# A change to a kernel

A Trainium2 kernel in Tile. Each change is traced through the code before it is run; then its result is given, and at the end why.

## The inputs

From the reference program:

~~~python
kernel_name = 'mk_gnn_preln_d1_gnn_r8_46fd88'
~~~

The reference program's inputs, by name, type and shape:

~~~text
x: float32 [12500, 160]
src: int32 [412500]
dst: int32 [412500]
edge_attr_10: float32 [412500, 10]
edge_attr_4: float32 [412500, 4]
node_vec1: float32 [12500, 1]
L0_gnn_W_si0: float32 [64, 64]
L0_gnn_W_si1: float32 [32, 32]
L0_gnn_W_l1_0: float32 [64, 64]
L0_gnn_W_l1_1: float32 [32, 32]
L0_gnn_W_l2_00: float32 [64, 64]
L0_gnn_W_l2_10: float32 [32, 64]
L0_gnn_W_l2_01: float32 [64, 32]
L0_gnn_W_l2_11: float32 [32, 32]
L0_gnn_W_fc1: float32 [10, 100]
L0_gnn_W_fc2: float32 [100, 192]
~~~

## The kernel

This version passes the check below. Lines that stand in the diff are not repeated here, as marked.

~~~python
import math
from contextlib import ExitStack
import concourse.bass as bass
import concourse.tile as tile
from concourse import mybir
from concourse.bass import ds, ts
from concourse._compat import with_exitstack
F32 = mybir.dt.float32
F32R = mybir.dt.float32r
I32 = mybir.dt.int32
AF = mybir.ActivationFunctionType
OP = mybir.AluOpType
AX = mybir.AxisListType
PSUM = bass.MemoryType.PSUM
# ... lines 15 to 179 stand in the diff
        ng = min(CG, G - g0)
# ... lines 181 to 203 stand in the diff
        nc.vector.scalar_tensor_tensor(m1[:, :nt], rel[:, :nt], float(NW - 1), m0[:, :nt],
# ... lines 205 to 361 stand in the diff
        np.asarray(v) for v in (x, src, dst, edge_attr_10, edge_attr_4, node_vec1))
# ... lines 363 to 371 stand in the diff
        o[E:] = v[-1]
        return o
# ... lines 374 to 387 stand in the diff
    import numpy as _np
    import concourse.bacc as _bacc
    import concourse.tile as _tile
    from concourse import mybir as _mybir
    from concourse.bass_utils import run_bass_kernel_spmd as _run
    laid = layout(*(inputs[n] for n in ("x", "src", "dst", "edge_attr_10", "edge_attr_4", "node_vec1")))
    laid += [_np.ascontiguousarray(inputs[n]) for n in _WEIGHTS]
    nc = _bacc.Bacc("TRN2", target_bir_lowering=False, num_devices=1)
    arrays, args = {}, []
# ... lines 397 to 403 stand in the diff
    r = _run(nc, [arrays], core_ids=[0])
    return r.results[0]["out_0_dram"]
~~~

## The check

Each version is built for the chip and then run in the instruction-level simulator with its race detector on. The run must end, and the outputs must be finite and agree with the reference within bounds. A version can fail by a data race, a semaphore race, a deadlock, NaN or inf, wrong values, a read of memory that it has not written, or a refusal by the build. The simulator fills memory that was never written with NaN and refuses most reads of bytes that still belong to an earlier tile. Tile gives a tile its slot at its first write; tiles of one tag take their slots in the order in which the code first writes them, while other ready work may be reordered; a deadlock over slots is found when the kernel is built.

## Change 1, to the kernel above

~~~diff
--- before.py
+++ after.py
@@ -15,165 +15,70 @@
 DRAM = bass.MemoryType.DRAM
 P = 128
 TG = 6
-TW = 3
-NW = 16
-WG = TG // TW
+NW = 32
 CG = 12
 LB = 4
 EG = TG * P
+H = EG // 2
 EPS = 1e-5
+BIG = float(2 ** 22)
+def plan(N, G):
+    NB = -(-N // P)
+    RG = min(RAW_GROUPS, G // 8)
+    raw, order, is_raw = list(range(RG)), [], []
+    for i, g in enumerate(range(RG, G)):
+        order.append(g)
+        is_raw.append(False)
+        if raw and i >= RAW_STEP and i % RAW_STEP == 0:
+            order.append(raw.pop(0))
+            is_raw.append(True)
+    order += raw
+    is_raw += [True] * len(raw)
+    batches = [list(range(i, min(i + LB, G))) for i in range(0, G, LB)]
+    where = {order[s]: b for b, ss in enumerate(batches) for s in ss}
+    last = []
+    for g in range(G):
+        last.append(max(where[g], last[-1] if last else 0))
+    emit, written, lims = {}, {}, {}
+    for b in range(NB):
+        node = (b + 1) * P + MARGIN
+        g = min(G - 1, -(-node * G // N)) if node < N else G - 1
+        k = max(where[q] for q in range(max(0, (b * P - MARGIN) * G // N), g + 1))
+        emit.setdefault(k, []).append(b)
+        written[b] = k
+    for k, ss in enumerate(batches):
+        done = sorted(b for b in range(NB) if written[b] < k)
+        for s in ss:
+            at = order[s] * N // G
+            lo = max([(b + 1) * P for b in done if b * P + P // 2 <= at], default=0)
+            hi = min([b * P for b in done if b * P + P // 2 > at], default=NB * P + NW)
+            lims[s] = (lo, hi - NW)
+    return order, is_raw, batches, emit, lims
+RAW_GROUPS = 12
+RAW_STEP = 16
+MARGIN = 160
 @with_exitstack
-def gnn_layer(ctx: ExitStack, tc: tile.TileContext, x, src, dst, dfirst, ea10, ea4, na,
+def gnn_layer(ctx: ExitStack, tc: tile.TileContext, xa, src, rawsrc, dst, dfirst, lims, ea10, ea4,
               w_si0, w_si1, w_l1_0, w_l1_1, w_00, w_10, w_01, w_11, w_fc1, w_fc2, out):
     nc = tc.nc
-    N = x.shape[0]
-    T = src.shape[1]
-    G = T // TG
+    N = xa.shape[0]
+    G = src.shape[1] // TG
     NB = -(-N // P)
     NCOL = NB * P + NW
     NCH = -(-G // CG)
+    _, is_raw, batches, emit, _ = plan(N, G)
+    raw_at = [s for s in range(G) if is_raw[s]]
+    RG = len(raw_at)
     const = ctx.enter_context(tc.tile_pool(name="const", bufs=1))
     dram = ctx.enter_context(tc.tile_pool(name="dram", bufs=1, space=DRAM))
     table = dram.tile([N, 160], F32, name="table")
-    def iota_f(shape, pattern, mult, name):
-        ti = const.tile(shape, I32, name=name + "_i")
-        nc.gpsimd.iota(ti, pattern=pattern, base=0, channel_multiplier=mult)
-        tf = const.tile(shape, F32, name=name)
-        nc.vector.tensor_copy(tf, ti)
-        return tf
-    diff = iota_f([P, P], [[1, P]], -1, "diff")
-    ident = const.tile([P, P], F32, name="ident")
-    nc.vector.tensor_scalar(ident, diff, 0.0, None, op0=OP.is_equal)
-    iota16 = iota_f([P, NW], [[1, NW]], 0, "iota16")
-    perm = const.tile([96, 32, 3], F32, name="perm")
-    nc.vector.tensor_copy(perm, ident[0:96, 0:96].rearrange("p (d w) -> p w d", d=3))
-    wld = const.tile([P, 8, 192], F32, name="wld")
-    nc.vector.memset(wld, 0.0)
-    wla = const.tile([64, 64], F32, name="wla")
-    wlb = const.tile([96, 96], F32, name="wlb")
-    wsa = const.tile([64, 64], F32, name="wsa")
-    wsb = const.tile([96, 96], F32, name="wsb")
-    wa1 = const.tile([P, 64], F32, name="wa1")
-    wa2 = const.tile([P, 64], F32, name="wa2")
-    wb1 = const.tile([P, 96], F32, name="wb1")
-    wbd = const.tile([64, 3, 96], F32, name="wbd")
-    w2 = const.tile([100, 192], F32, name="w2")
-    for t_ in (wlb, wsb, wa1, wb1, wbd):
-        nc.vector.memset(t_, 0.0)
-    cl2 = 0.5 * 0.25 / math.sqrt(96.0)
-    cl3 = cl2 / math.sqrt(3.0)
-    c2 = math.sqrt(2.0) / (math.sqrt(10.0) * 10.0)
-    slot = [0]
-    def wload(dst_ap, w, rows, off, scale):
-        k, n = w.shape
-        i = slot[0] % 8
-        slot[0] += 1
-        nc.scalar.dma_start(wld[off:off + k, i, 0:n], w)
-        nc.vector.tensor_scalar(dst_ap, wld[off:off + k, i, 0:n], scale, None, op0=OP.mult)
-    wload(wla, w_l1_0, 64, 0, 1.0 / 8.0)
-    for d in range(3):
-        wload(wlb[32 * d:32 * d + 32, 32 * d:32 * d + 32], w_l1_1, 32, 32 * d, 1.0 / math.sqrt(32.0))
-    wload(w2, w_fc2, 100, 0, c2)
-    wload(wsa, w_si0, 64, 0, 1.0 / 8.0)
-    for d in range(3):
-        wload(wsb[32 * d:32 * d + 32, 32 * d:32 * d + 32], w_si1, 32, 32 * d, 1.0 / math.sqrt(32.0))
-        wload(wb1[32 * d:32 * d + 32, 32 * d:32 * d + 32], w_11, 32, 32 * d, cl2)
-        wload(wbd[:, d, 32 * d:32 * d + 32], w_01, 64, 0, cl2)
-    wload(wa1[96:128], w_10, 32, 96, cl3)
-    wload(wa2[0:32], w_10, 32, 0, cl3)
-    wload(wa2[32:64], w_10, 32, 32, cl3)
-    wload(wa2[64:128], w_00, 64, 64, cl2)
-    w1f = const.tile([10, 100], F32, name="w1f")
-    nc.scalar.dma_start(w1f, w_fc1)
-    w1h = const.tile([10, 100], F32R, name="w1h")
-    w1l = const.tile([10, 100], F32R, name="w1l")
-    nc.scalar.copy(w1h, w1f)
-    nc.vector.tensor_tensor(w1l, w1f, w1h.bitcast(F32), op=OP.subtract)
-    w1s = const.tile([40, 100], F32R, name="w1s")
-    for r in range(4):
-        nc.scalar.dma_start(w1s[10 * r:10 * r + 10].bitcast(F32), (w1h if r < 2 else w1l).bitcast(F32))
-    at = const.tile([P, NB], F32, name="at")
-    nc.scalar.dma_start(at, na)
+    selfi = dram.tile([N, 160], F32, name="selfi")
+    spill = dram.tile([max(RG, 1), P, TG, 161], F32, name="spill")
     acca = const.tile([64, NCOL], F32, name="acca")
     accb = const.tile([96, NCOL], F32, name="accb")
-    nc.gpsimd.memset(acca[:, NB * P:], 0.0)
-    nc.gpsimd.memset(accb[:, NB * P:], 0.0)
     cntp = const.tile([P, G], F32, name="cntp")
-    def blocks(b0, nb):
-        full = min(b0 + nb, N // P) - b0
-        if full > 0:
-            yield b0, full, P
-        if b0 + nb > N // P and N % P:
-            yield N // P, 1, N % P
-    CB = 7
-    with tc.tile_pool(name="np", bufs=3) as np_, tc.tile_pool(name="npp", bufs=2, space=PSUM) as npp:
-        for b0 in range(0, NB, CB):
-            nb = min(CB, NB - b0)
-            xt = np_.tile([P, CB, 160], F32, name="xt")
-            for bb, n_, rows in blocks(b0, nb):
-                if rows < P:
-                    nc.vector.memset(xt[:, bb - b0, :], 0.0)
-                nc.sync.dma_start(
-                    xt[:rows, bb - b0:bb - b0 + n_, :],
-                    x[bb * P:bb * P + (n_ - 1) * P + rows, :].rearrange("(b p) c -> p b c", p=rows))
-            st = np_.tile([P, CB, 6], F32, name="st")
-            mv = np_.tile([P, CB, 2], F32, name="mv")
-            for i in range(nb):
-                nc.vector.bn_stats(st[:, i, :], xt[:, i, :])
-                nc.vector.bn_aggr(mv[:, i, :], st[:, i, :])
-            ve = np_.tile([P, CB], F32, name="ve")
-            sd = np_.tile([P, CB], F32, name="sd")
-            r0 = np_.tile([P, CB], F32, name="r0")
-            q = np_.tile([P, CB], F32, name="q")
-            nc.vector.tensor_scalar(ve[:, :nb], mv[:, :nb, 1], EPS, None, op0=OP.add)
-            nc.scalar.activation(sd[:, :nb], ve[:, :nb], AF.Sqrt)
-            nc.vector.reciprocal(r0[:, :nb], sd[:, :nb])
-            nc.vector.tensor_tensor(q[:, :nb], r0[:, :nb], r0[:, :nb], op=OP.mult)
-            nc.vector.tensor_tensor(q[:, :nb], q[:, :nb], ve[:, :nb], op=OP.mult)
-            nc.vector.tensor_scalar(q[:, :nb], q[:, :nb], -0.5, 1.5, op0=OP.mult, op1=OP.add)
-            nc.vector.tensor_tensor(r0[:, :nb], r0[:, :nb], q[:, :nb], op=OP.mult)
-            xn = np_.tile([P, CB, 160], F32, name="xn")
-            for i in range(nb):
-                nc.gpsimd.tensor_scalar(xn[:, i, 0:64], xt[:, i, 0:64], mv[:, i, 0:1], r0[:, i:i + 1],
-                                        op0=OP.subtract, op1=OP.mult)
-                nc.vector.tensor_scalar(xn[:, i, 64:160].rearrange("p (d u) -> p d u", d=3),
-                                        xt[:, i, 64:160].rearrange("p (u d) -> p d u", d=3),
-                                        mv[:, i, 0:1], r0[:, i:i + 1], op0=OP.subtract, op1=OP.mult)
-            for q0 in range(0, nb, 4):
-                qn = min(4, nb - q0)
-                pa = npp.tile([64, 4, P], F32, name="pa")
-                pb = npp.tile([96, 4, P], F32, name="pb")
-                for i in range(qn):
-                    nc.tensor.transpose(pa[:, i, :], xn[:, q0 + i, 0:64], ident)
-                    nc.tensor.transpose(pb[:, i, :], xn[:, q0 + i, 64:160], ident)
-                c0 = (b0 + q0) * P
-                nc.scalar.activation(acca[:, c0:c0 + qn * P].rearrange("p (b c) -> p b c", b=qn),
-                                     pa[:, :qn, :], AF.Relu)
-                nc.scalar.activation(accb[:, c0:c0 + qn * P].rearrange("p (b c) -> p b c", b=qn),
-                                     pb[:, :qn, :], AF.Relu)
-            yo = np_.tile([P, CB, 160], F32, name="yo")
-            for q0 in range(0, nb, 3):
-                qn = min(3, nb - q0)
-                py = npp.tile([P, 3, 160], F32, name="py")
-                for i in range(qn):
-                    cs = ts(b0 + q0 + i, P)
-                    nc.tensor.matmul(py[:, i, 0:64], acca[:, cs], wla, start=True, stop=True)
-                    nc.tensor.matmul(py[:, i, 64:160], accb[:, cs], wlb, start=True, stop=True)
-                nc.vector.tensor_tensor(
-                    yo[:, q0:q0 + qn, :], py[:, :qn, :],
-                    at[:, b0 + q0:b0 + q0 + qn].unsqueeze(2).to_broadcast([P, qn, 160]), op=OP.mult)
-            for bb, n_, rows in blocks(b0, nb):
-                nc.sync.dma_start(
-                    table[bb * P:bb * P + (n_ - 1) * P + rows, :].rearrange("(b p) c -> p b c", p=rows),
-                    yo[:rows, bb - b0:bb - b0 + n_, :])
     chunk = ctx.enter_context(tc.tile_pool(name="chunk", bufs=2))
     yp = ctx.enter_context(tc.tile_pool(name="yp", bufs=5))
-    wk = ctx.enter_context(tc.tile_pool(name="wk", bufs=2))
-    xp = ctx.enter_context(tc.tile_pool(name="xp", bufs=3))
-    ps_h = ctx.enter_context(tc.tile_pool(name="ps_h", bufs=2, space=PSUM))
-    ps_w = ctx.enter_context(tc.tile_pool(name="ps_w", bufs=2, space=PSUM))
-    ps_g = ctx.enter_context(tc.tile_pool(name="ps_g", bufs=2, space=PSUM))
-    ps_l = ctx.enter_context(tc.tile_pool(name="ps_l", bufs=2, space=PSUM))
     chunks = {}
     def load_chunk(c):
         g0 = c * CG
@@ -181,23 +86,26 @@
         nt = ng * TG
         sc = chunk.tile([P, CG * TG], I32, name="sc")
         dc = chunk.tile([P, CG * TG], I32, name="dc")
-        fc = chunk.tile([P, CG * WG], I32, name="fc")
+        fc = chunk.tile([P, CG], I32, name="fc")
         ec = chunk.tile([P, CG * TG, 4], F32, name="ec")
         raw = chunk.tile([10 * CG, EG], F32, name="raw")
         hi = chunk.tile([10 * CG, EG], F32R, name="hi")
-        lo = chunk.tile([10 * CG, EG], F32R, name="lo")
         rel = chunk.tile([P, CG * TG], F32, name="rel")
         nc.sync.dma_start(sc[:, :nt], src[:, g0 * TG:g0 * TG + nt])
         nc.sync.dma_start(raw, ea10[c * 10 * CG:(c + 1) * 10 * CG, :])
         nc.sync.dma_start(dc[:, :nt], dst[:, g0 * TG:g0 * TG + nt])
-        nc.sync.dma_start(fc[:, :ng * WG], dfirst[0:1, g0 * WG:(g0 + ng) * WG].partition_broadcast(P))
+        nc.sync.dma_start(fc[:, :ng], dfirst[0:1, g0:g0 + ng].partition_broadcast(P))
         nc.sync.dma_start(ec[:, :nt, :], ea4[:, g0 * TG:g0 * TG + nt, :])
+        chunks[c] = (sc, ec, rel, fc, hi, dc, raw)
+    def prep_chunk(c):
+        sc, ec, rel, fc, hi, dc, raw = chunks[c]
+        g0 = c * CG
+        ng = min(CG, G - g0)
+        nt = ng * TG
         nc.scalar.copy(hi, raw)
-        nc.vector.tensor_tensor(lo, raw, hi.bitcast(F32), op=OP.subtract)
-        nw = ng * WG
-        nc.vector.tensor_tensor(rel[:, :nt].rearrange("p (w t) -> p w t", t=TW),
-                                dc[:, :nt].rearrange("p (w t) -> p w t", t=TW),
-                                fc[:, :nw].unsqueeze(2).to_broadcast([P, nw, TW]), op=OP.subtract)
+        nc.vector.tensor_tensor(rel[:, :nt].rearrange("p (g t) -> p g t", t=TG),
+                                dc[:, :nt].rearrange("p (g t) -> p g t", t=TG),
+                                fc[:, :ng].unsqueeze(2).to_broadcast([P, ng, TG]), op=OP.subtract)
         m0 = chunk.tile([P, CG * TG], F32, name="m0")
         m1 = chunk.tile([P, CG * TG], F32, name="m1")
         nc.vector.tensor_scalar(m0[:, :nt], rel[:, :nt], 0.0, None, op0=OP.is_lt)
@@ -205,157 +113,391 @@
                                        op0=OP.is_gt, op1=OP.add)
         nc.vector.tensor_reduce(cntp[:, g0:g0 + ng], m1[:, :nt].rearrange("p (g t) -> p g t", t=TG),
                                 axis=AX.X, op=OP.add)
-        chunks[c] = (sc, ec, rel, fc, hi, lo)
+        nc.vector.tensor_tensor(raw.bitcast(F32R), raw, hi.bitcast(F32), op=OP.subtract)
+    firsts = const.tile([1, G], I32, name="firsts")
+    nc.scalar.dma_start(firsts, dfirst)
     state = {}
-    def gather(g):
-        sc = chunks[g // CG][0]
-        j = (g % CG) * TG
-        yt = yp.tile([P, TG, 160], F32, name="yt")
+    def gather(sc, j, source, cols):
+        yt = yp.tile([P, TG, 161], F32, name="yt")
         for k in range(TG):
             nc.gpsimd.indirect_dma_start(
-                out=yt[:, k, :], out_offset=None, in_=table,
+                out=yt[:, k, 0:cols], out_offset=None, in_=source,
                 in_offset=bass.IndirectOffsetOnAxis(ap=sc[:, j + k:j + k + 1], axis=0))
-        state["y", g] = yt
-    def radial(g):
-        hi, lo = chunks[g // CG][4:6]
-        i = (g % CG) * 10
-        r = wk.tile([40, EG], F32R, name="r")
-        for q in range(4):
-            nc.sync.dma_start(r[10 * q:10 * q + 10].bitcast(F32),
-                              (lo if q % 2 else hi)[i:i + 10].bitcast(F32))
-        ht = wk.tile([100, EG], F32, name="ht")
-        H = EG // 2
-        for hf in range(2):
+        return yt
+    if RG:
+        rs = const.tile([P, RG * TG], I32, name="rs")
+        nc.sync.dma_start(rs, rawsrc)
+    load_chunk(0)
+    def iota_f(shape, pattern, mult, name):
+        ti = const.tile(shape, I32, name=name + "_i")
+        nc.gpsimd.iota(ti, pattern=pattern, base=0, channel_multiplier=mult)
+        tf = const.tile(shape, F32, name=name)
+        nc.vector.tensor_copy(tf, ti)
+        return tf
+    iotaw = iota_f([P, NW], [[1, NW]], 0, "iotaw")
+    ident = iota_f([P, P], [[1, P]], -1, "ident")
+    nc.vector.tensor_scalar(ident, ident, 0.0, None, op0=OP.is_equal)
+    ones = const.tile([P, P], F32, name="ones")
+    nc.vector.memset(ones, 1.0)
+    perm = const.tile([96, 96], F32, name="perm")
+    nc.vector.tensor_copy(perm.rearrange("p (w d) -> p w d", d=3),
+                          ident[0:96, 0:96].rearrange("p (d w) -> p w d", d=3))
+    wna = const.tile([64, 2, 64], F32, name="wna")
+    wnb = const.tile([96, 2, 96], F32, name="wnb")
+    wa1 = const.tile([P, 64], F32, name="wa1")
+    wa2 = const.tile([64, 64], F32, name="wa2")
+    wb1 = const.tile([96, 96], F32, name="wb1")
+    wbd = const.tile([P, 3, 96], F32, name="wbd")
+    w2 = const.tile([100, 192], F32, name="w2")
+    w1f = const.tile([10, 100], F32, name="w1f")
+    w1h = const.tile([10, 100], F32R, name="w1h")
+    w1l = const.tile([10, 100], F32R, name="w1l")
+    w1s = const.tile([40, 100], F32R, name="w1s")
+    for t_ in (wnb, wb1, wbd):
+        nc.vector.memset(t_, 0.0)
+    cl2 = 0.5 * 0.25 / math.sqrt(96.0)
+    cl3 = cl2 / math.sqrt(3.0)
+    c2 = math.sqrt(2.0) / (math.sqrt(10.0) * 10.0)
+    cv = 1.0 / math.sqrt(32.0)
+    with tc.tile_pool(name="wld", bufs=1) as wp:
+        wld = wp.tile([P, 4, 192], F32, name="wld")
+        def wload(slot, w, off):
+            k, n = w.shape
+            nc.scalar.dma_start(wld[off:off + k, slot, 0:n], w)
+        def wput(dst_ap, slot, off, k, n, scale):
+            nc.vector.tensor_scalar(dst_ap, wld[off:off + k, slot, 0:n], scale, None, op0=OP.mult)
+        wl2 = wp.tile([P, 6, 64], F32, name="wl2")
+        nc.scalar.dma_start(wl2[0:64, 0, :], w_l1_0)
+        nc.scalar.dma_start(wl2[0:64, 1, :], w_si0)
+        for d in range(3):
+            nc.scalar.dma_start(wl2[32 * d:32 * d + 32, 2, 0:32], w_l1_1)
+            nc.scalar.dma_start(wl2[32 * d:32 * d + 32, 3, 0:32], w_si1)
+        nc.vector.tensor_scalar(wna, wl2[0:64, 0:2, :], 1.0 / 8.0, None, op0=OP.mult)
+        for d in range(3):
+            r = slice(32 * d, 32 * d + 32)
+            nc.vector.tensor_scalar(wnb[r, 0, r], wl2[r, 2, 0:32], cv, None, op0=OP.mult)
+            nc.vector.tensor_scalar(wnb[r, 1, :].rearrange("p (w d) -> p d w", d=3)[:, d, :],
+                                    wl2[r, 3, 0:32], cv, None, op0=OP.mult)
+        wload(0, w_fc2, 0)
+        wput(w2, 0, 0, 100, 192, c2)
+        for d in range(3):
+            wload(1, w_11, 32 * d)
+        wload(1, w_10, 96)
+        for d in range(3):
+            r = slice(32 * d, 32 * d + 32)
+            wput(wb1[r, r], 1, 32 * d, 32, 32, cl2)
+        wput(wa1[96:128, :], 1, 96, 32, 64, cl3)
+        wload(2, w_00, 0)
+        wput(wa2, 2, 0, 64, 64, cl2)
+        wload(2, w_01, 64)
+        for d in range(3):
+            wput(wbd[64:128, d, 32 * d:32 * d + 32], 2, 64, 64, 32, cl2)
+        nc.scalar.dma_start(w1f, w_fc1)
+        nc.scalar.copy(w1h, w1f)
+        nc.vector.tensor_tensor(w1l, w1f, w1h.bitcast(F32), op=OP.subtract)
+        for r in range(4):
+            nc.scalar.dma_start(w1s[10 * r:10 * r + 10].bitcast(F32), (w1h if r < 2 else w1l).bitcast(F32))
+    def blocks(b0, nb):
+        full = min(b0 + nb, N // P) - b0
+        if full > 0:
+            yield b0, full, P
+        if b0 + nb > N // P and N % P:
+            yield N // P, 1, N % P
+    def rows_of(ap, bb, n_, rows):
+        return ap[bb * P:bb * P + (n_ - 1) * P + rows, :].rearrange("(b p) c -> p b c", p=rows)
+    def normed(pool, xt, nb, cap):
+        st = pool.tile([P, cap, 6], F32, name="st")
+        mv = pool.tile([P, cap, 2], F32, name="mv")
+        for i in range(nb):
+            nc.vector.bn_stats(st[:, i, :], xt[:, i, 0:160])
+            nc.vector.bn_aggr(mv[:, i, :], st[:, i, :])
+        ve = pool.tile([P, cap], F32, name="ve")
+        r0 = pool.tile([P, cap], F32, name="r0")
+        q = pool.tile([P, cap], F32, name="q")
+        nc.vector.tensor_scalar(ve[:, :nb], mv[:, :nb, 1], EPS, None, op0=OP.add)
+        nc.scalar.activation(q[:, :nb], ve[:, :nb], AF.Sqrt)
+        nc.vector.reciprocal(r0[:, :nb], q[:, :nb])
+        nc.vector.tensor_tensor(q[:, :nb], r0[:, :nb], r0[:, :nb], op=OP.mult)
+        nc.vector.tensor_tensor(q[:, :nb], q[:, :nb], ve[:, :nb], op=OP.mult)
+        nc.vector.tensor_scalar(q[:, :nb], q[:, :nb], -0.5, 1.5, op0=OP.mult, op1=OP.add)
+        nc.vector.tensor_tensor(r0[:, :nb], r0[:, :nb], q[:, :nb], op=OP.mult)
+        xn = pool.tile([P, cap, 160], F32, name="xn")
+        for i in range(nb):
+            nc.vector.tensor_scalar(xn[:, i, 0:64], xt[:, i, 0:64], mv[:, i, 0:1], r0[:, i:i + 1],
+                                    op0=OP.subtract, op1=OP.mult)
+            nc.vector.tensor_scalar(xn[:, i, 64:160].rearrange("p (d u) -> p d u", d=3),
+                                    xt[:, i, 64:160].rearrange("p (u d) -> p d u", d=3),
+                                    mv[:, i, 0:1], r0[:, i:i + 1], op0=OP.subtract, op1=OP.mult)
+        return xn
+    def transposed(pool, pa_, pb_, xn, q0, qn):
+        ha = pool.tile([64, 4, P], F32, name="ha")
+        hb = pool.tile([96, 4, P], F32, name="hb")
+        pa, pb = pa_(), pb_()
+        for i in range(qn):
+            nc.tensor.transpose(pa[:, i, :], xn[:, q0 + i, 0:64], ident)
+        nc.scalar.activation(ha[:, :qn, :], pa[:, :qn, :], AF.Relu)
+        for i in range(qn):
+            nc.tensor.transpose(pb[:, i, :], xn[:, q0 + i, 64:160], ident)
+        nc.scalar.activation(hb[:, :qn, :], pb[:, :qn, :], AF.Relu)
+        return ha, hb
+    CB = 7
+    with tc.tile_pool(name="np", bufs=2) as np_, tc.tile_pool(name="npp", bufs=2, space=PSUM) as npp:
+        zt = np_.tile([96, 512], F32, name="zt", bufs=1)
+        nc.vector.memset(zt, 0.0)
+        for i in range(RG):
+            yt = gather(rs, i * TG, xa, 161)
+            nc.sync.dma_start(spill[i], yt)
+        for b0 in range(0, NB, CB):
+            nb = min(CB, NB - b0)
+            xt = np_.tile([P, CB, 161], F32, name="xt", bufs=3)
+            for bb, n_, rows in blocks(b0, nb):
+                if rows < P:
+                    nc.vector.memset(xt[:, bb - b0, :], 0.0)
+                nc.sync.dma_start(xt[:rows, bb - b0:bb - b0 + n_, :], rows_of(xa, bb, n_, rows))
+            xn = normed(np_, xt, nb, CB)
+            yo = np_.tile([P, 2, CB, 160], F32, name="yo")
+            for q0 in range(0, nb, 4):
+                qn = min(4, nb - q0)
+                ha, hb = transposed(np_, lambda: npp.tile([64, 4, P], F32, name="pa"),
+                                    lambda: npp.tile([96, 4, P], F32, name="pb"), xn, q0, qn)
+                for i in range(qn):
+                    py = npp.tile([P, 2, 160], F32, name="py", bufs=3)
+                    nc.tensor.matmul(py[:, :, 0:64], ha[:, i, :], wna, start=True, stop=True)
+                    nc.tensor.matmul(py[:, :, 64:160], hb[:, i, :], wnb, start=True, stop=True)
+                    nc.scalar.activation(yo[:, :, q0 + i, :], py, AF.Copy,
+                                         scale=xt[:, q0 + i, 160:161])
+            for bb, n_, rows in blocks(b0, nb):
+                nc.sync.dma_start(rows_of(table, bb, n_, rows), yo[:rows, 0, bb - b0:bb - b0 + n_, :])
+                nc.sync.dma_start(rows_of(selfi, bb, n_, rows), yo[:rows, 1, bb - b0:bb - b0 + n_, :])
+        for c0 in range(0, NCOL, 512):
+            c1 = min(c0 + 512, NCOL)
+            nc.scalar.dma_start(acca[:, c0:c1], zt[0:64, :c1 - c0])
+            nc.scalar.dma_start(accb[:, c0:c1], zt[:, :c1 - c0])
+    def onehot(oh, relc, eac):
+        nc.vector.tensor_tensor(oh[:, :, 0, :], iotaw.unsqueeze(1).to_broadcast([P, TG, NW]),
+                                relc.unsqueeze(2).to_broadcast([P, TG, NW]), op=OP.is_equal)
+        nc.vector.tensor_tensor(oh[:, :, 1:5, :], oh[:, :, 0:1, :].to_broadcast([P, TG, 4, NW]),
+                                eac.unsqueeze(3).to_broadcast([P, TG, 4, NW]), op=OP.mult)
+    def dots(tm, qt, yt, eac):
+        nc.vector.tensor_tensor(tm, yt[:, :, 64:160].rearrange("p t (d u) -> p t d u", d=3),
+                                eac[:, :, 1:4].unsqueeze(3).to_broadcast([P, TG, 3, 32]), op=OP.mult)
+        nc.vector.tensor_tensor(qt, tm[:, :, 0, :], tm[:, :, 1, :], op=OP.add)
+        nc.vector.tensor_tensor(qt, qt, tm[:, :, 2, :], op=OP.add)
+    def weights(pw, ht, i):
+        for k in range(2):
+            nc.tensor.matmul(pw[:, k, :], ht[:, (2 * i + k) * P:(2 * i + k + 1) * P], w2, start=True, stop=True)
+    def product(pt, pw, yt, qt, i):
+        ks = slice(2 * i, 2 * i + 2)
+        nc.vector.tensor_tensor(
+            pt[:, :, 0:96].rearrange("p t (d u) -> p t d u", d=3),
+            pw[:, :, 128:160].unsqueeze(2).to_broadcast([P, 2, 3, 32]),
+            yt[:, ks, 64:160].rearrange("p t (d u) -> p t d u", d=3), op=OP.mult)
+        nc.vector.tensor_tensor(pt[:, :, 96:128], pw[:, :, 160:192], qt[:, ks, :], op=OP.mult)
+        nc.vector.tensor_tensor(
+            pt[:, :, 128:256].rearrange("p t (k u) -> p t k u", k=2),
+            pw[:, :, 0:128].rearrange("p t (k u) -> p t k u", k=2),
+            yt[:, ks, 0:64].unsqueeze(2).to_broadcast([P, 2, 2, 64]), op=OP.mult)
+    def aggregate(pg, pt, oh, t, k):
+        o = oh[:, t, :, :].rearrange("p j n -> p (j n)")
+        nc.tensor.matmul(pg[:, 0:2 * NW], pt[:, k, 0:128], o[:, 0:2 * NW], start=(t == 0), stop=False)
+        nc.tensor.matmul(pg[:, 2 * NW:6 * NW], pt[:, k, 128:256], o[:, NW:5 * NW], start=False, stop=(t == TG - 1))
+    def pick(x1, x2, pg, s):
+        nc.scalar.copy(x1[0:96, s, :], pg[0:96, NW:2 * NW])
+        nc.scalar.copy(x1[96:128, s, :], pg[96:128, 0:NW])
+        nc.scalar.copy(x2[0:64, 0, s, :], pg[0:64, 2 * NW:3 * NW])
+        nc.scalar.copy(x2[64:128, :, s, :], pg[64:128, 3 * NW:6 * NW].rearrange("p (d n) -> p d n", d=3))
+    def linear(pl, x1, x2, nw):
+        c = nw * NW
+        f = lambda t_: t_.rearrange("p w n -> p (w n)")
+        nc.tensor.matmul(pl[0:64, 0, 0:c], wa1[96:128, :], f(x1[96:128, 0:nw, :]), start=True, stop=False)
+        nc.tensor.matmul(pl[0:64, 0, 0:c], wa2, f(x2[0:64, 0, 0:nw, :]), start=False, stop=True)
+        nc.tensor.matmul(pl[:, 1, 0:c], wb1, f(x1[0:96, 0:nw, :]), start=True, stop=False)
+        for d in range(3):
+            nc.tensor.matmul(pl[:, 1, 0:c], wbd[64:128, d, :], f(x2[64:128, d, 0:nw, :]), start=False, stop=(d == 2))
+    def accumulate(pl, base, i):
+        sa = acca[:, ds(base, NW)]
+        sb = accb[:, ds(base, NW)]
+        nc.vector.tensor_tensor(sa, pl[0:64, 0, i * NW:(i + 1) * NW], sa, op=OP.add)
+        nc.vector.tensor_tensor(sb, pl[:, 1, i * NW:(i + 1) * NW], sb, op=OP.add)
+    with ExitStack() as es:
+        wk = es.enter_context(tc.tile_pool(name="wk", bufs=2))
+        rw = es.enter_context(tc.tile_pool(name="rw", bufs=1))
+        ps_h = es.enter_context(tc.tile_pool(name="ps_h", bufs=2, space=PSUM))
+        ps_w = es.enter_context(tc.tile_pool(name="ps_w", bufs=2, space=PSUM))
+        ps_g = es.enter_context(tc.tile_pool(name="ps_g", bufs=2, space=PSUM))
+        ps_l = es.enter_context(tc.tile_pool(name="ps_l", bufs=1, space=PSUM))
+        ps_m = es.enter_context(tc.tile_pool(name="ps_m", bufs=1, space=PSUM))
+        def edge_slices(g):
+            j = (g % CG) * TG
+            c = chunks[g // CG]
+            return c[2][:, j:j + TG], c[1][:, j:j + TG, :]
+        def radial_in(g):
+            hi, raw = chunks[g // CG][4], chunks[g // CG][6]
+            i = (g % CG) * 10
+            r = wk.tile([40, EG], F32R, name="r")
+            for q in range(4):
+                nc.sync.dma_start(r[10 * q:10 * q + 10].bitcast(F32),
+                                  (raw if q % 2 else hi.bitcast(F32))[i:i + 10])
+            state["r", g] = r
+        def radial(g, hf):
+            r = state["r", g]
+            if hf == 0:
+                state["h", g] = wk.tile([100, EG], F32, name="ht")
+            ht = state["h", g]
             ph = ps_h.tile([100, H], F32, name="ph")
             nc.tensor.matmul(ph, w1s, r[:, hf * H:(hf + 1) * H], start=True, stop=True)
             nc.scalar.activation(ht[:, hf * H:(hf + 1) * H], ph, AF.Relu)
-        state["h", g] = ht
-    def product(pt, pw, yt, k0):
-        nc.vector.tensor_tensor(
-            pt[:, :, 192:320].rearrange("p t (k u) -> p t k u", k=2),
-            pw[:, :, 0:128].rearrange("p t (k u) -> p t k u", k=2),
-            yt[:, k0:k0 + 2, 0:64].unsqueeze(2).to_broadcast([P, 2, 2, 64]), op=OP.mult)
-        for q in range(2):
-            nc.vector.tensor_tensor(
-                pt[:, :, 96 * q:96 * q + 96].rearrange("p t (d u) -> p t d u", d=3),
-                pw[:, :, 128 + 32 * q:160 + 32 * q].unsqueeze(2).to_broadcast([P, 2, 3, 32]),
-                yt[:, k0:k0 + 2, 64:160].rearrange("p t (d u) -> p t d u", d=3), op=OP.mult)
-    def onehot(pool, relc, eac):
-        eq = pool.tile([P, TG, NW], F32, name="eq")
-        nc.vector.tensor_tensor(eq, iota16.unsqueeze(1).to_broadcast([P, TG, NW]),
-                                relc.unsqueeze(2).to_broadcast([P, TG, NW]), op=OP.is_equal)
-        oh = pool.tile([P, TG, 4, NW], F32, name="oh")
-        nc.vector.tensor_tensor(oh, eq.unsqueeze(2).to_broadcast([P, TG, 4, NW]),
-                                eac.unsqueeze(3).to_broadcast([P, TG, 4, NW]), op=OP.mult)
-        return oh
-    def aggregate(pg, w, pt, kk, oh, k, first, last):
-        o = oh[:, k, :, :].rearrange("p j n -> p (j n)")
-        nc.tensor.matmul(pg[:, w, 0:2 * NW], pt[:, kk, 0:128], o[:, 0:2 * NW], start=first, stop=False)
-        nc.tensor.matmul(pg[0:64, w, 6 * NW:9 * NW], pt[:, kk, 256:320], o[:, NW:4 * NW], start=False, stop=False)
-        nc.tensor.matmul(pg[:, w, 2 * NW:6 * NW], pt[:, kk, 128:256], o, start=False, stop=last)
-    def pick(pg, nw, x1, x2, x3, w0):
-        s = slice(w0, w0 + nw)
-        nc.scalar.copy(x1[0:96, s, :], pg[0:96, 0:nw, 0:NW])
-        nc.scalar.copy(x1[96:128, s, :], pg[96:128, 0:nw, NW:2 * NW])
-        nc.scalar.copy(x2[0:32, s, :], pg[0:32, 0:nw, 4 * NW:5 * NW])
-        nc.scalar.copy(x2[32:64, s, :], pg[32:64, 0:nw, 5 * NW:6 * NW])
-        nc.scalar.copy(x2[64:128, s, :], pg[64:128, 0:nw, 2 * NW:3 * NW])
-        nc.scalar.copy(x3[:, :, s, :].rearrange("p d w n -> p w d n"),
-                       pg[0:64, 0:nw, 6 * NW:9 * NW].rearrange("p w (d n) -> p w d n", d=3))
-    def linear(pl, x1, x2, x3, nw):
-        c = nw * NW
-        f = lambda t_: t_.rearrange("p w n -> p (w n)")
-        nc.tensor.matmul(pl[0:64, 0, 0:c], wa1, f(x1[:, 0:nw, :]), start=True, stop=False)
-        nc.tensor.matmul(pl[0:64, 0, 0:c], wa2, f(x2[:, 0:nw, :]), start=False, stop=True)
-        nc.tensor.matmul(pl[:, 1, 0:c], wb1, f(x1[:, 0:nw, :]), start=True, stop=False)
-        for d in range(3):
-            nc.tensor.matmul(pl[:, 1, 0:c], wbd[:, d, :], f(x3[:, d, 0:nw, :]), start=False, stop=(d == 2))
-    def edges(g):
-        sc, ec, rel, fc, hi, lo = chunks[g // CG]
-        j = (g % CG) * TG
-        yt = state.pop(("y", g))
-        ht = state.pop(("h", g))
-        oh = onehot(wk, rel[:, j:j + TG], ec[:, j:j + TG, :])
-        pg = ps_g.tile([P, WG, 9 * NW], F32, name="pg")
-        for k0 in range(0, TG, 2):
+        def group_onehot(g):
+            state["o", g] = wk.tile([P, TG, 5, NW], F32, name="oh")
+            onehot(state["o", g], *edge_slices(g))
+        def group_dots(g):
+            tm = wk.tile([P, TG, 3, 32], F32, name="tm", bufs=1)
+            state["q", g] = wk.tile([P, TG, 32], F32, name="qt")
+            dots(tm, state["q", g], state["y", g], edge_slices(g)[1])
+        def group_product(g, i):
             pw = ps_w.tile([P, 2, 192], F32, name="pw")
+            weights(pw, state["h", g], i)
+            pt = wk.tile([P, 2, 256], F32, name="pt", bufs=3)
+            product(pt, pw, state["y", g], state["q", g], i)
+            state["p", g, i] = pt
+        def group_aggregate(g, i):
+            if i == 0:
+                state["g", g] = ps_g.tile([P, 6 * NW], F32, name="pg")
+            pt = state.pop(("p", g, i))
             for k in range(2):
-                nc.tensor.matmul(pw[:, k, :], ht[:, (k0 + k) * P:(k0 + k + 1) * P], w2, start=True, stop=True)
-            pt = wk.tile([P, 2, 320], F32, name="pt", bufs=3)
-            product(pt, pw, yt, k0)
-            for k in range(2):
-                kt = k0 + k
-                aggregate(pg, kt // TW, pt, k, oh, kt, kt == 0, kt == TG - 1)
-        b = g // LB
-        if g % LB == 0:
-            state["x", b] = (xp.tile([P, LB * WG, NW], F32, name="x1"),
-                             xp.tile([P, LB * WG, NW], F32, name="x2"),
-                             xp.tile([64, 3, LB * WG, NW], F32, name="x3"))
-        pick(pg, WG, *state["x", b], (g % LB) * WG)
-    def finish(b):
-        x1, x2, x3 = state.pop(("x", b))
-        g0 = b * LB
-        nw = min(LB, G - g0) * WG
-        pl = ps_l.tile([96, 2, LB * WG * NW], F32, name="pl")
-        linear(pl, x1, x2, x3, nw)
-        fc = chunks[g0 // CG][3]
-        w0 = (g0 % CG) * WG
-        _, bases = nc.values_load_multi_w_load_instructions(
-            fc[0:1, w0:w0 + nw], engines=[mybir.EngineType.DVE], min_val=0, max_val=N - 1,
-            skip_runtime_bounds_check_because="destinations are node indices below N")
-        for i in range(nw):
-            sa = acca[:, ds(bases[i], NW)]
-            sb = accb[:, ds(bases[i], NW)]
-            nc.vector.tensor_tensor(sa, pl[0:64, 0, i * NW:(i + 1) * NW], sa, op=OP.add)
-            nc.vector.tensor_tensor(sb, pl[:, 1, i * NW:(i + 1) * NW], sb, op=OP.add)
-    def self_interaction(c0):
-        c1 = min(c0 + 512, NB * P)
-        for acc, w in ((acca, wsa), (accb, wsb)):
-            pp = ps_l.tile([96, 512], F32, name="pl")
-            m = acc.shape[0]
-            nc.tensor.matmul(pp[:m, :c1 - c0], w, acc[:, c0:c1], start=True, stop=True)
-            nc.scalar.copy(acc[:, c0:c1], pp[:m, :c1 - c0])
-    si = list(range(0, NB * P, 512))
-    load_chunk(0)
-    ready = []
-    for s in range(G + 2):
-        if s % CG == 2 and s // CG + 1 < NCH:
-            load_chunk(s // CG + 1)
-        if s < G:
-            gather(s)
-            radial(s)
-        if 0 <= s - 1 < G:
-            if si:
-                self_interaction(si.pop(0))
-            g = s - 1
-            edges(g)
-            if g % LB == LB - 1 or g == G - 1:
-                ready.append(g // LB)
-        if s >= G:
-            while si:
-                self_interaction(si.pop(0))
-        while ready and not si:
-            finish(ready.pop(0))
-    for b0 in range(0, NB, 3):
-        nb = min(3, NB - b0)
-        xt = wk.tile([P, 3, 160], F32, name="xf")
-        for bb, n_, rows in blocks(b0, nb):
-            nc.sync.dma_start(
-                xt[:rows, bb - b0:bb - b0 + n_, :],
-                x[bb * P:bb * P + (n_ - 1) * P + rows, :].rearrange("(b p) c -> p b c", p=rows))
-        po = ps_w.tile([P, 3, 160], F32, name="pw")
-        for i in range(nb):
-            nc.tensor.matmul(po[:, i, 0:64], acca[:, ts(b0 + i, P)], ident[0:64, 0:64], start=True, stop=True)
-            nc.tensor.matmul(po[:, i, 64:160], accb[:, ts(b0 + i, P)],
-                             perm.rearrange("p w d -> p (w d)"), start=True, stop=True)
-        ot = wk.tile([P, 3, 160], F32, name="of")
-        for bb, n_, rows in blocks(b0, nb):
-            for i in range(bb - b0, bb - b0 + n_):
-                nc.vector.scalar_tensor_tensor(ot[:rows, i, :], po[:rows, i, :], at[:rows, b0 + i:b0 + i + 1],
-                                               xt[:rows, i, :], op0=OP.mult, op1=OP.add)
-            nc.sync.dma_start(
-                out[bb * P:bb * P + (n_ - 1) * P + rows, :].rearrange("(b p) c -> p b c", p=rows),
-                ot[:rows, bb - b0:bb - b0 + n_, :])
+                aggregate(state["g", g], pt, state["o", g], 2 * i + k, k)
+        def group_pick(g, b, s):
+            if s == 0:
+                state["x", b] = (wk.tile([P, LB, NW], F32, name="x1"), wk.tile([P, 3, LB, NW], F32, name="x2"))
+            pick(*state["x", b], state.pop(("g", g)), s)
+            for k in ("y", "h", "q", "o", "r"):
+                state.pop((k, g))
+        def batch_finish(b):
+            x1, x2 = state.pop(("x", b))
+            ss = batches[b]
+            nb = len(ss)
+            pl = ps_l.tile([96, 2, LB * NW], F32, name="pl")
+            linear(pl, x1, x2, nb)
+            _, bases = nc.values_load_multi_w_load_instructions(
+                firsts[0:1, ss[0]:ss[0] + nb], engines=[mybir.EngineType.DVE], min_val=0, max_val=N - 1,
+                skip_runtime_bounds_check_because="destinations are node indices below N")
+            for i in range(nb):
+                accumulate(pl, bases[i], i)
+        def raw_load(s):
+            rr = rw.tile([P, TG, 161], F32, name="rr")
+            nc.sync.dma_start(rr, spill[raw_at.index(s)])
+            state["rr", s] = rr
+        def raw_norm(s, k):
+            state["rn", s, k] = normed(rw, state["rr", s][:, 2 * k:2 * k + 2, :], 2, 2)
+        def raw_turn(s, k):
+            xn = state.pop(("rn", s, k))
+            ha = rw.tile([64, 2, P], F32, name="ha")
+            hb = rw.tile([96, 2, P], F32, name="hb")
+            pm = ps_m.tile([96, 2, 2, P], F32, name="pm")
+            for i in range(2):
+                nc.tensor.transpose(pm[0:64, 0, i, :], xn[:, i, 0:64], ident)
+                nc.tensor.transpose(pm[:, 1, i, :], xn[:, i, 64:160], ident)
+            nc.scalar.activation(ha, pm[0:64, 0, :, :], AF.Relu)
+            nc.scalar.activation(hb, pm[:, 1, :, :], AF.Relu)
+            state["rh", s, k] = ha, hb
+        def raw_linear(s, k):
+            ha, hb = state.pop(("rh", s, k))
+            py = ps_m.tile([P, 2, 160], F32, name="pm")
+            for i in range(2):
+                nc.tensor.matmul(py[:, i, 0:64], ha[:, i, :], wna[:, 0, :], start=True, stop=True)
+                nc.tensor.matmul(py[:, i, 64:160], hb[:, i, :], wnb[:, 0, :], start=True, stop=True)
+            ks = slice(2 * k, 2 * k + 2)
+            nc.vector.tensor_tensor(state["y", s][:, ks, 0:160], py,
+                                    state["rr", s][:, ks, 160:161].to_broadcast([P, 2, 160]), op=OP.mult)
+            if k == 2:
+                state.pop(("rr", s))
+        def rows_for(s):
+            if s >= G:
+                return
+            if is_raw[s]:
+                state["y", s] = yp.tile([P, TG, 161], F32, name="yt")
+            else:
+                state["y", s] = gather(chunks[s // CG][0], (s % CG) * TG, table, 160)
+        def raw_step(s, i):
+            if s + 3 < G and is_raw[s + 3]:
+                raw_norm(s + 3, i)
+            if s + 2 < G and is_raw[s + 2]:
+                raw_turn(s + 2, i)
+                if i:
+                    raw_linear(s + 2, i - 1)
+            if s + 1 < G and is_raw[s + 1] and i == 0:
+                raw_linear(s + 1, 2)
+        def load_out(b):
+            rows = min(P, N - b * P)
+            xo = wk.tile([P, 161], F32, name="xo")
+            so = wk.tile([P, 160], F32, name="so")
+            nc.sync.dma_start(xo[:rows], xa[b * P:b * P + rows, :])
+            nc.sync.dma_start(so[:rows], selfi[b * P:b * P + rows, :])
+            return b, rows, xo, so
+        def write_out(b, rows, xo, so):
+            po = ps_m.tile([P, 160], F32, name="pm")
+            nc.tensor.matmul(po[:, 0:64], acca[:, ts(b, P)], ident[0:64, 0:64], start=True, stop=True)
+            nc.tensor.matmul(po[:, 64:160], accb[:, ts(b, P)], perm, start=True, stop=True)
+            ot = wk.tile([P, 160], F32, name="ot")
+            nc.vector.scalar_tensor_tensor(ot[:rows], po[:rows], xo[:rows, 160:161], xo[:rows, 0:160],
+                                           op0=OP.mult, op1=OP.add)
+            nc.vector.tensor_tensor(ot[:rows], ot[:rows], so[:rows], op=OP.add)
+            nc.sync.dma_start(out[b * P:b * P + rows, :], ot[:rows])
+        YL = 3
+        with tc.manual_schedule():
+            prep_chunk(0)
+            if NCH > 1:
+                load_chunk(1)
+            for s in range(YL):
+                rows_for(s)
+            for s in range(min(2, G)):
+                radial_in(s)
+            radial(0, 0)
+            radial(0, 1)
+            group_onehot(0)
+            group_dots(0)
+            group_product(0, 0)
+            closing, waiting, loaded = [], [], []
+            for s in range(G):
+                m, c = s % CG, s // CG
+                if m == 2 and c >= 1 and c + 1 < NCH:
+                    load_chunk(c + 1)
+                if m == 5 and c + 1 < NCH:
+                    prep_chunk(c + 1)
+                rows_for(s + YL)
+                if s + 4 < G and is_raw[s + 4]:
+                    raw_load(s + 4)
+                if s + 2 < G:
+                    radial_in(s + 2)
+                for i in range(3):
+                    if s + 1 < G:
+                        if i < 2:
+                            radial(s + 1, i)
+                        if i == 1:
+                            group_onehot(s + 1)
+                        if i == 2:
+                            group_dots(s + 1)
+                    nx = (s, i + 1) if i < 2 else (s + 1, 0)
+                    if nx[0] < G:
+                        group_product(*nx)
+                    group_aggregate(s, i)
+                    raw_step(s, i)
+                    if i == 1 and closing:
+                        batch_finish(closing[0])
+                        waiting += emit.get(closing.pop(0), [])
+                    if i == 2 and loaded:
+                        write_out(*loaded.pop(0))
+                    if i == 2 and waiting and not loaded:
+                        loaded.append(load_out(waiting.pop(0)))
+                group_pick(s, s // LB, s % LB)
+                if s % LB == LB - 1 or s == G - 1:
+                    closing.append(s // LB)
+            for b in closing:
+                batch_finish(b)
+                waiting += emit.get(b, [])
+            for b in waiting:
+                loaded.append(load_out(b))
+                write_out(*loaded.pop(0))
 def layout(x, src, dst, edge_attr_10, edge_attr_4, node_vec1):
     import numpy as np
     x, src, dst, edge_attr_10, edge_attr_4, node_vec1 = (
@@ -363,9 +505,7 @@
     N, E = x.shape[0], src.shape[0]
     G = -(-E // EG)
     Ep = G * EG
-    T = G * TG
     NCH = -(-G // CG)
-    NB = -(-N // P)
     def pad1(v):
         o = np.empty((Ep,), np.int32)
         o[:E] = v
@@ -374,14 +514,20 @@
     sp, dp = pad1(src), pad1(dst)
     e4 = np.zeros((Ep, 4), np.float32)
     e4[:E] = edge_attr_4
-    e10 = np.zeros((NCH * CG * EG, 10), np.float32)
+    e10 = np.zeros((Ep, 10), np.float32)
     e10[:E] = edge_attr_10
-    av = np.zeros((NB * P, 1), np.float32)
-    av[:N] = node_vec1
+    order, is_raw, _, _, lims = plan(N, G)
+    o = np.asarray(order)
+    tiles = lambda v: v.reshape((G, TG, P) + v.shape[1:])
     c = np.ascontiguousarray
-    return [c(x), c(sp.reshape(T, P).T), c(dp.reshape(T, P).T), c(dp[::TW * P].reshape(1, -1)),
-            c(e10.reshape(NCH * CG, EG, 10).transpose(0, 2, 1).reshape(NCH * CG * 10, EG)),
-            c(e4.reshape(T, P, 4).transpose(1, 0, 2)), c(av.reshape(NB, P).T)]
+    cols = lambda v: c(np.moveaxis(v, 2, 0).reshape((P, -1) + v.shape[3:]))
+    st = tiles(sp)[o]
+    rawst = st[[s for s in range(G) if is_raw[s]] or [0]]
+    g10 = np.zeros((NCH * CG, 10, EG), np.float32)
+    g10[:G] = e10.reshape(G, EG, 10)[o].transpose(0, 2, 1)
+    lim = np.asarray([[lims[s][q] for s in range(G)] for q in range(2)], np.float32).reshape(1, 2, G)
+    return [c(np.concatenate([x, node_vec1], axis=1)), cols(st), cols(rawst), cols(tiles(dp)[o]),
+            c(dp[::EG][o].reshape(1, G)), lim, c(g10.reshape(NCH * CG * 10, EG)), cols(tiles(e4)[o])]
 _WEIGHTS = ["L0_gnn_W_si0", "L0_gnn_W_si1", "L0_gnn_W_l1_0", "L0_gnn_W_l1_1", "L0_gnn_W_l2_00",
             "L0_gnn_W_l2_10", "L0_gnn_W_l2_01", "L0_gnn_W_l2_11", "L0_gnn_W_fc1", "L0_gnn_W_fc2"]
 def kernel(**inputs):
@@ -397,7 +543,7 @@
     for i, a in enumerate(laid):
         arrays[f"in_{i}_dram"] = a
         args.append(nc.dram_tensor(f"in_{i}_dram", a.shape, _mybir.dt.from_np(a.dtype), kind="ExternalInput").ap())
-    shape = laid[0].shape
+    shape = (laid[0].shape[0], 160)
     args.append(nc.dram_tensor("out_0_dram", shape, F32, kind="ExternalOutput").ap())
     with _tile.TileContext(nc) as tc:
         gnn_layer(tc, *args)
~~~

### Trace

1. Hunks in order.
- Constants: `NW` 16→32, one window per group of 6 tiles. `plan` is added, with `RAW_GROUPS = 12`, `RAW_STEP = 16`.
- Setup: DRAM tiles `table`, `selfi`, `spill`; new weights `wna`, `wnb`, `wa1`, `wa2`, `wb1`, `wbd`; PSUM pool `npp`.
- Chunks: `load_chunk` is split from `prep_chunk`; the low part is written in place over `raw`.
- Main part: pools `wk` (2), `rw` (1), `ps_h/w/g` (2 each), `ps_l`, `ps_m` (1 each); raw groups through `raw_load`, `raw_norm`, `raw_turn`, `raw_linear`; output through `load_out`/`write_out`; all under `tc.manual_schedule()`.
- Host: `layout` permutes groups by `order` and passes `xa` with 161 columns.

2. PSUM room. The node phase has `pa` 2, `pb` 2 and `py` 3, which is 7 banks. The main phase has `ph` [100,384] ×2, `pw` [P,2,192] ×2, `pg` [P,192] ×2, `pl` 1 and `pm` 1, which is 8 banks. Each tile is at most 2 KiB (`pm` is 2·2·128·4 = 2048 B). It fits.

3. Does the new column packing still pair weights with attributes? `oh` plane 0 is the bare one-hot and planes 1:5 are the attributes. `pg[:, 0:2*NW]` gets `pt` 0:128 against planes 0 and 1. `x1[0:96]` takes `NW:2*NW` (attribute 0) for `w_11`. `x1[96:128]` takes `0:NW`, with `qt` already holding the dot product, for `w_10`. `pg[:, 2*NW:6*NW]` rows 0:64 at attribute 0 go to `w_00`, and rows 64:128 at attributes 1..3 go to `w_01`. The scales `cl2` and `cl3` agree with the old ones.

4. Accumulation bits: could `start=False` at t = 0 read stale sums? The Trainium skill's PSUM page says the first flagged matmul clears the whole bank over its quadrants. `pt[:, k, 0:128]` covers all four quadrants and runs first, so the second matmul overwrites its disjoint columns. `pl` uses row tiles 96, then 0, then the full array, then 64. For its two 64-row tiles no fault is shown there.

5. Unwritten bytes: `wa1` is written only at 96:128, and `linear` reads `wa1[96:128, :]`. `wbd` is memset. `yt` column 160 is unwritten after a table gather, but `product` and `dots` read only 0:160. `acca`/`accb` are filled from `zt` in pieces up to `NCOL`. The spill reads 161 columns that the `xa` gather wrote. `lims` is passed and unused. Nothing opens here.

6. Ordinary slots in the loop at step s. `yt`: s..s+3 live, 5 slots. `r`: s+1 and s+2 live. `ht`: s and s+1. `pt`: (s,i+1) is written before (s,i) is consumed, 2 of 3. `x1/x2`: batch b is consumed at i == 1 of the next group, before that group's pick. `chunk`: chunk 2 is loaded at s = 14, after group 11 was last used. These all close.

7. Raw groups, by hand. For any G ≥ 8, RG = min(12, G//8) ≥ 1, so at least one raw position exists. Call it R. With a long list the first is R = 17 (16 satisfies `i >= RAW_STEP and i % RAW_STEP == 0`, after 17 ordinary groups). Step 13 loads `rr`. Step 14 runs `raw_norm(17, 0)`, `(17, 1)`, `(17, 2)`. Step 15 runs turn 0 at i=0; turn 1 then linear 0 at i=1; turn 2 then linear 1 at i=2. Step 16 runs linear 2.

8. Can three `xn` live in one slot? `normed(rw, ...)` allocates `pool.tile([P, cap, 160], F32, name="xn")` from `rw`, `bufs=1`. `xn(17,1)` is written at step 14, i=1. The readers of `xn(17,0)` are the transposes of `raw_turn(17, 0)` at step 15. In written order the vector engine waits there for a later PE instruction, and that PE instruction follows matmuls needing later `pt` products from the vector engine. That is a cycle if the manual schedule keeps the written order. If transposes could be hoisted, this one might dissolve, so a firmer case is sought.

9. `ha`, `hb` and `pm`, one slot each. The tag order of `pm` at step 15 is turn 0, turn 1 (i=1), linear 0 (i=1, `py` with `name="pm"`). The tag order of `ha` is turn 0, turn 1.
- `nc.scalar.activation(ha, pm[0:64, 0, :, :], AF.Relu)` of turn 1 first-writes the second `ha`, so it needs the first `ha` released.
- The first `ha` is read by `nc.tensor.matmul(py[:, i, 0:64], ha[:, i, :], ...)` of linear 0.
- That matmul first-writes the third `pm`, so it needs turn 1's `pm` released.
- Turn 1's `pm` is released only after turn 1's Relu has read it.

The Relu waits for the matmul and the matmul waits for the Relu. Moving other ready work cannot break this, since both tags keep their first-write order.

10. Is there an escape by an override of `bufs`? `ha`, `hb`, `xn` and `pm` carry none; the pools say `name="rw", bufs=1` and `name="ps_m", bufs=1`. `if i: raw_linear(s + 2, i - 1)` stands after `raw_turn(s + 2, i)`. No escape.

11. Remaining places. If raw groups stand next to each other at the end of `order` (small G), `rr` with one slot has the same trouble: `raw_load(s + 4)` precedes the last read of position s+3. The tail `loaded.append(load_out(b)); write_out(*loaded.pop(0))` would leave one block unwritten if the loop ends with `loaded` non-empty; that depends on G and N. Both would come after the slot cycle.

12. Weighing: the `ha`/`pm` cycle holds on every schedule for any G ≥ 8, and the `xn` one holds in written order. A slot deadlock is found while the kernel is built, before any value is computed. The possible missing output block ranks below it. The forecast is a deadlock at build.

Verdict before the run: it deadlocks (chance of passing: 6 in 100).

### Result

The version deadlocked.

~~~text
DeadlockException: Deadlock detected!
Tile r_3432 (needed by I-3433, InstDMACopy from kernel.py::339) is waiting for a slot of tag 'r' (without tag= or offset=, a tile's tag is its name) of pool 'wk' (bufs=2); all of that tag's slots are held by r_3176, r_3316.
Tile xn_3251 (needed by I-3252, InstTensorScalarPtr from kernel.py::226) is waiting for a slot of tag 'xn' (without tag= or offset=, a tile's tag is its name) of pool 'rw' (bufs=1); all of that tag's slots are held by xn_3213.
If the tiles on a line above must be live at the same time, raise bufs= for their tag or give some of them another tag.
  line 548, in kernel: with _tile.TileContext(nc) as tc:
~~~

## Trying a fix

Step 8 found it: `xn_3213`, from `raw_norm(17, 0)`, holds the one `rw` slot `xn_3251` needs before any `raw_turn`; `r_3432` waits behind `r_3176` and `r_3316`. Step 9's `ha`/`pm` cycle hides behind it. Three `xn` slots and consumer-first order are needed.

~~~diff
--- before.py
+++ after.py
@@ -206,5 +206,5 @@
     def rows_of(ap, bb, n_, rows):
         return ap[bb * P:bb * P + (n_ - 1) * P + rows, :].rearrange("(b p) c -> p b c", p=rows)
-    def normed(pool, xt, nb, cap):
+    def normed(pool, xt, nb, cap, xb=2):
         st = pool.tile([P, cap, 6], F32, name="st")
         mv = pool.tile([P, cap, 2], F32, name="mv")
@@ -222,5 +222,5 @@
         nc.vector.tensor_scalar(q[:, :nb], q[:, :nb], -0.5, 1.5, op0=OP.mult, op1=OP.add)
         nc.vector.tensor_tensor(r0[:, :nb], r0[:, :nb], q[:, :nb], op=OP.mult)
-        xn = pool.tile([P, cap, 160], F32, name="xn")
+        xn = pool.tile([P, cap, 160], F32, name="xn", bufs=xb)
         for i in range(nb):
             nc.vector.tensor_scalar(xn[:, i, 0:64], xt[:, i, 0:64], mv[:, i, 0:1], r0[:, i:i + 1],
@@ -385,9 +385,9 @@
                 accumulate(pl, bases[i], i)
         def raw_load(s):
-            rr = rw.tile([P, TG, 161], F32, name="rr")
+            rr = rw.tile([P, TG, 161], F32, name="rr", bufs=max(sum(is_raw[q:q + 4]) for q in range(G)))
             nc.sync.dma_start(rr, spill[raw_at.index(s)])
             state["rr", s] = rr
         def raw_norm(s, k):
-            state["rn", s, k] = normed(rw, state["rr", s][:, 2 * k:2 * k + 2, :], 2, 2)
+            state["rn", s, k] = normed(rw, state["rr", s][:, 2 * k:2 * k + 2, :], 2, 2, 3)
         def raw_turn(s, k):
             xn = state.pop(("rn", s, k))
@@ -420,12 +420,12 @@
                 state["y", s] = gather(chunks[s // CG][0], (s % CG) * TG, table, 160)
         def raw_step(s, i):
+            if s + 1 < G and is_raw[s + 1] and i == 0:
+                raw_linear(s + 1, 2)
+            if s + 2 < G and is_raw[s + 2]:
+                if i:
+                    raw_linear(s + 2, i - 1)
+                raw_turn(s + 2, i)
             if s + 3 < G and is_raw[s + 3]:
                 raw_norm(s + 3, i)
-            if s + 2 < G and is_raw[s + 2]:
-                raw_turn(s + 2, i)
-                if i:
-                    raw_linear(s + 2, i - 1)
-            if s + 1 < G and is_raw[s + 1] and i == 0:
-                raw_linear(s + 1, 2)
         def load_out(b):
             rows = min(P, N - b * P)
@@ -499,4 +499,6 @@
                 loaded.append(load_out(b))
                 write_out(*loaded.pop(0))
+            while loaded:
+                write_out(*loaded.pop(0))
 def layout(x, src, dst, edge_attr_10, edge_attr_4, node_vec1):
     import numpy as np
~~~

Three `xn` pieces now fit, and each `raw_linear` frees `ha`, `hb` and `pm` before the next `raw_turn`. `rr` gets as many slots as raw groups overlap, one if they stand apart. The final `while loaded` closes the missing-block risk of step 11. Two more `xn` slots cost 2560 bytes a partition. Room, windows and output margins are uncertain, but the slot order now closes. Chance of passing: 77 in 100.

The patched version passed the check.

The run confirms that the patched version builds and checks correctly; it was not run on a chip. The patch cures the fault, giving up the old order in `raw_step` and 2560 bytes a partition for `xn`. Where raw groups stand within four positions of each other, the `rr` hunk adds one to three more slots of 3872 bytes a partition each. The `rr` and `while loaded` hunks were not tested alone, so neither is proven. "from `raw_norm(17, 0)`" rests on G: the message names no position.

## Why change 1 failed

The message shows one `xn` tile waiting for the only slot while an earlier one holds it. By Tile's rule a tile holds its slot until its last use is done, and a tag's first writes keep code order by the check's own text. Before the change no raw groups existed: each `xn` came from a pool with `bufs=3`, and its transposes stood in the same pass of the node loop. No piece had to outlive its successor's first write.

On a chip. The build stops while the instructions are being ordered, so no program exists and nothing reaches a chip.

The trace in hindsight. The forecast was right. Steps 8 and 9 hold; the message does not name the `ha`/`pm` cycle of step 9. Two side remarks are false, and neither bears on the forecast. Step 1 calls `wa1`, `wa2`, `wb1` and `wbd` new, but the kernel before the change has them in another packing. Step 11 says that the `rr` trouble would come after the slot cycle, but if the first two raw positions are adjacent, `raw_load(s + 4)` stands before `raw_norm(s + 3, 0)` in the same step, so the `rr` wait comes first.

Step 8 waited on "if the manual schedule keeps the written order"; the message's `xn` line agrees with that order. Step 11's two doubts rest on G and N. The patched version covers both: it counts raw positions in every four for the `rr` slots, and empties `loaded` at the end. Its run does not show whether either was needed.

Step 4 left a pair in `pl` unexamined. It looked only at the two 64-row tiles and skipped the adjacent `wa1[96:128, :]` and `wa2` matmuls, from different row tiles into one bank but not of one tiling mode. The patched version leaves them, and it passed the check.

To carry over. When a change spreads a staged computation over loop steps under a manual schedule, write out each tag's first writes and last uses in code order. For each first write that reuses a slot, check that the last use of the tile that held it stands earlier. Where it stands later, check whether that use waits for the new write, through the order of an engine or through another tag; if it does, the build deadlocks.
